# Spacer instructions and wait placement before the statistics, top-8 and row-store instructions in the attention and autocorrelation phases

A Trainium2 kernel in raw Bass, reviewed for correctness before it was run.

## The reference

~~~python
import numpy as np
import jax
import jax.numpy as jnp
def _softmax(x, axis=-1):
    return jax.nn.softmax(x, axis=axis)
def _gelu(x):
    return jax.nn.gelu(x, approximate=True)
def _silu(x):
    return jax.nn.silu(x)
def _sigmoid(x):
    return jax.nn.sigmoid(x)
def _layernorm(x, axis=-1, eps=1e-05):
    m = jnp.mean(x, axis=axis, keepdims=True)
    v = jnp.var(x, axis=axis, keepdims=True)
    return (x - m) / jnp.sqrt(v + eps)
def _scatter_add(tgt, idx, src, axis=0):
    return tgt.at[idx].add(src)
def _segment_sum(src, seg, n):
    return jax.ops.segment_sum(src, seg, n)
kernel_name = 'mk_decoder_preln_d1_seqx_r4_195fe3'
def setup_inputs(seed: int=0):
    np.random.seed(seed)
    _w = jnp.asarray
    def _rec_inputs():
        import jax
        import jax.numpy as jnp
        _rk = jax.random.key(seed)
        x = -0.000125 + 0.9999 * jax.random.normal(jax.random.fold_in(_rk, 1), (16, 128, 1024), jnp.float32)
        _lenS = 128 - jax.random.randint(jax.random.fold_in(_rk, 7), (16,), 0, max(1, 128 // 4) + 1, jnp.int32)
        _lenS2 = 128 - jax.random.randint(jax.random.fold_in(_rk, 8), (16,), 0, max(1, 128 // 4) + 1, jnp.int32)
        _ctx_4096P = jax.random.normal(jax.random.fold_in(_rk, 11), (16, 16, 1024), jnp.float32)
        _ctx_4096c = jax.random.dirichlet(jax.random.fold_in(_rk, 511), 0.3 * jnp.ones((16,), jnp.float32), (16, 128))
        _ctx_4096t = jnp.einsum('bsk,bkd->bsd', _ctx_4096c, _ctx_4096P)
        _ctx_4096t = _ctx_4096t * jax.lax.rsqrt(jnp.mean(jnp.square(_ctx_4096t)) + 1e-12) * 0.953939
        ctx_4096 = -1.52775e-05 + 0.999936 * (_ctx_4096t + 0.3 * jax.random.normal(jax.random.fold_in(_rk, 611), (16, 128, 1024), jnp.float32))
        return (x, ctx_4096)
    x, ctx_4096 = _rec_inputs()
    def _L0_attn_setup():
        import jax, jax.numpy as jnp
        import numpy as np
        import math
        B, T, D_IN, D_OUT = (2, 512, 1024, 1024)
        N_HEADS, N_KV = (32, 8)
        HEAD_DIM = D_OUT // N_HEADS
        GROUP_SIZE = N_HEADS // N_KV
        ROPE_BASE = 500000.0
        CTX = 512
        def _rope_tables(head_dim, base, seq_len):
            inv_freq = 1.0 / base ** (jnp.arange(0, head_dim, 2, dtype=jnp.float32) / head_dim)
            t = jnp.arange(seq_len, dtype=jnp.float32)
            freqs = jnp.einsum('i,j->ij', t, inv_freq)
            return (jnp.cos(freqs), jnp.sin(freqs))
        def _apply_rope(x, cos, sin):
            x1, x2 = jnp.split(x, 2, axis=-1)
            c = cos[None, None]
            s = sin[None, None]
            return jnp.concatenate([x1 * c - x2 * s, x1 * s + x2 * c], axis=-1)
        key = jax.random.key(seed)
        ks = jax.random.split(key, 5)
        scale = 0.02
        return {'x': jax.random.normal(ks[0], (B, T, D_IN), dtype=jnp.float32), 'Wq': jax.random.normal(ks[1], (D_IN, D_OUT), dtype=jnp.float32) * scale, 'Wk': jax.random.normal(ks[2], (D_IN, N_KV * HEAD_DIM), dtype=jnp.float32) * scale, 'Wv': jax.random.normal(ks[3], (D_IN, N_KV * HEAD_DIM), dtype=jnp.float32) * scale, 'Wo': jax.random.normal(ks[4], (D_OUT, D_OUT), dtype=jnp.float32) * scale}
    _L0_attn_all = _L0_attn_setup()
    _L0_attn_in = {k: v for k, v in _L0_attn_all.items() if k in ('Wq', 'Wk', 'Wv', 'Wo')}
    del _L0_attn_all
    def _L0_xattn_setup():
        import jax, jax.numpy as jnp
        import numpy as np
        H = 8
        C = 2
        def _autocorrelation(Q, K, V):
            B, L, D = Q.shape
            d = D // H
            q = Q.reshape(B, L, H, d).transpose(0, 2, 1, 3)
            k = K.reshape(B, L, H, d).transpose(0, 2, 1, 3)
            v = V.reshape(B, L, H, d).transpose(0, 2, 1, 3)
            qf = jnp.fft.fft(q, axis=2)
            kf = jnp.fft.fft(k, axis=2)
            corr = jnp.fft.ifft(qf * jnp.conj(kf), axis=2).real
            topk = int(C * np.log(L))
            w, idx = jax.lax.top_k(corr.transpose(0, 1, 3, 2), topk)
            w = jax.nn.softmax(w, axis=-1)
            pos = jnp.arange(L)[:, None]
            out = jnp.zeros_like(v)
            for i in range(topk):
                g = jnp.minimum(idx[:, :, None, :, i] + pos, L - 1)
                out = out + w[:, :, None, :, i] * jnp.take_along_axis(v, g, axis=2)
            return out.transpose(0, 2, 1, 3).reshape(B, L, D)
        key = jax.random.key(seed)
        k1, k2, k3 = jax.random.split(key, 3)
        B, L, D = (16, 128, 1024)
        Q = jax.random.normal(k1, (B, L, D), dtype=jnp.float32)
        K = jax.random.normal(k2, (B, L, D), dtype=jnp.float32)
        V = jax.random.normal(k3, (B, L, D), dtype=jnp.float32)
        return {'Q': Q, 'K': K, 'V': V}
    _L0_xattn_all = _L0_xattn_setup()
    _L0_xattn_in = {k: v for k, v in _L0_xattn_all.items() if k in ()}
    del _L0_xattn_all
    def _L0_ffn_setup():
        import jax, jax.numpy as jnp
        import numpy as np
        N_STREAMS = 4
        DIM = 256
        SINKHORN_ITERS = 50
        SINKHORN_TAU = 0.1
        RMS_EPS = 1.1920929e-07
        def sinkhorn_log(logits, num_iters=SINKHORN_ITERS, tau=SINKHORN_TAU):
            Z = logits / tau
            u0 = jnp.zeros(Z.shape[:-1], Z.dtype)
            v0 = jnp.zeros_like(u0)
            def step(carry, _):
                u, v = carry
                u = -jax.nn.logsumexp(Z + v[..., None, :], axis=-1)
                v = -jax.nn.logsumexp(Z + u[..., :, None], axis=-2)
                return ((u, v), None)
            (u, v), _ = jax.lax.scan(step, (u0, v0), None, length=num_iters)
            return jnp.exp(Z + u[..., :, None] + v[..., None, :])
        key = jax.random.key(seed)
        ks = jax.random.split(key, 6)
        B, T = (4, 512)
        n, C = (N_STREAMS, DIM)
        wd = n * C
        x = jax.random.normal(ks[0], (B, T, wd), dtype=jnp.float32)
        W_res = 0.01 * jax.random.normal(ks[1], (n * n, wd), dtype=jnp.float32)
        W_pre = 0.01 * jax.random.normal(ks[2], (n, wd), dtype=jnp.float32)
        W_post = 0.01 * jax.random.normal(ks[3], (n, wd), dtype=jnp.float32)
        H_res_base = jnp.full((n, n), -0.5, dtype=jnp.float32)
        H_res_base = H_res_base.at[jnp.arange(n), jnp.arange(n)].set(0.0)
        H_pre_base = jnp.zeros((n,), dtype=jnp.float32).at[0].set(1.0)
        H_post_base = jnp.zeros((n,), dtype=jnp.float32)
        gate = jnp.array([5.0], dtype=jnp.float32)
        W_branch = 1.0 / np.sqrt(C) * jax.random.normal(ks[4], (C, C), dtype=jnp.float32)
        return {'x': x, 'W_res': W_res, 'W_pre': W_pre, 'W_post': W_post, 'H_res_base': H_res_base, 'H_pre_base': H_pre_base, 'H_post_base': H_post_base, 'gate': gate, 'W_branch': W_branch}
    _L0_ffn_all = _L0_ffn_setup()
    _L0_ffn_in = {k: v for k, v in _L0_ffn_all.items() if k in ('W_res', 'W_pre', 'W_post', 'H_res_base', 'H_pre_base', 'H_post_base', 'gate', 'W_branch')}
    del _L0_ffn_all
    return {'x': x, 'ctx_4096': ctx_4096, 'L0_attn_Wq': _L0_attn_in['Wq'], 'L0_attn_Wk': _L0_attn_in['Wk'], 'L0_attn_Wv': _L0_attn_in['Wv'], 'L0_attn_Wo': _L0_attn_in['Wo'], 'L0_ffn_W_res': _L0_ffn_in['W_res'], 'L0_ffn_W_pre': _L0_ffn_in['W_pre'], 'L0_ffn_W_post': _L0_ffn_in['W_post'], 'L0_ffn_H_res_base': _L0_ffn_in['H_res_base'], 'L0_ffn_H_pre_base': _L0_ffn_in['H_pre_base'], 'L0_ffn_H_post_base': _L0_ffn_in['H_post_base'], 'L0_ffn_gate': _L0_ffn_in['gate'], 'L0_ffn_W_branch': _L0_ffn_in['W_branch']}
def reference(x, ctx_4096, L0_attn_Wq, L0_attn_Wk, L0_attn_Wv, L0_attn_Wo, L0_ffn_W_res, L0_ffn_W_pre, L0_ffn_W_post, L0_ffn_H_res_base, L0_ffn_H_pre_base, L0_ffn_H_post_base, L0_ffn_gate, L0_ffn_W_branch):
    import jax
    import jax.numpy as jnp
    def _L0_attn_ref(x, Wq, Wk, Wv, Wo):
        import jax, jax.numpy as jnp
        import numpy as np
        import math
        B, T, D_IN, D_OUT = (2, 512, 1024, 1024)
        N_HEADS, N_KV = (32, 8)
        HEAD_DIM = D_OUT // N_HEADS
        GROUP_SIZE = N_HEADS // N_KV
        ROPE_BASE = 500000.0
        CTX = 512
        def _rope_tables(head_dim, base, seq_len):
            inv_freq = 1.0 / base ** (jnp.arange(0, head_dim, 2, dtype=jnp.float32) / head_dim)
            t = jnp.arange(seq_len, dtype=jnp.float32)
            freqs = jnp.einsum('i,j->ij', t, inv_freq)
            return (jnp.cos(freqs), jnp.sin(freqs))
        def _apply_rope(x, cos, sin):
            x1, x2 = jnp.split(x, 2, axis=-1)
            c = cos[None, None]
            s = sin[None, None]
            return jnp.concatenate([x1 * c - x2 * s, x1 * s + x2 * c], axis=-1)
        b, t, _ = x.shape
        cos, sin = _rope_tables(HEAD_DIM, ROPE_BASE, t)
        q = (x @ Wq).reshape(b, t, N_HEADS, HEAD_DIM).transpose(0, 2, 1, 3)
        k = (x @ Wk).reshape(b, t, N_KV, HEAD_DIM).transpose(0, 2, 1, 3)
        v = (x @ Wv).reshape(b, t, N_KV, HEAD_DIM).transpose(0, 2, 1, 3)
        q = _apply_rope(q, cos, sin)
        k = _apply_rope(k, cos, sin)
        k_h = jnp.repeat(k, GROUP_SIZE, axis=1)
        v_h = jnp.repeat(v, GROUP_SIZE, axis=1)
        scores = jnp.einsum('bhqd,bhkd->bhqk', q, k_h) / math.sqrt(HEAD_DIM)
        causal = jnp.triu(jnp.ones((t, t), dtype=bool), k=1)
        scores = jnp.where(causal[None, None], jnp.finfo(scores.dtype).min, scores)
        attn = jax.nn.softmax(scores, axis=-1)
        ctx = jnp.einsum('bhqk,bhkd->bhqd', attn, v_h)
        ctx = ctx.transpose(0, 2, 1, 3).reshape(b, t, D_OUT)
        return ctx @ Wo
    def _L0_xattn_ref(Q, K, V):
        import jax, jax.numpy as jnp
        import numpy as np
        H = 8
        C = 2
        def _autocorrelation(Q, K, V):
            B, L, D = Q.shape
            d = D // H
            q = Q.reshape(B, L, H, d).transpose(0, 2, 1, 3)
            k = K.reshape(B, L, H, d).transpose(0, 2, 1, 3)
            v = V.reshape(B, L, H, d).transpose(0, 2, 1, 3)
            qf = jnp.fft.fft(q, axis=2)
            kf = jnp.fft.fft(k, axis=2)
            corr = jnp.fft.ifft(qf * jnp.conj(kf), axis=2).real
            topk = int(C * np.log(L))
            w, idx = jax.lax.top_k(corr.transpose(0, 1, 3, 2), topk)
            w = jax.nn.softmax(w, axis=-1)
            pos = jnp.arange(L)[:, None]
            out = jnp.zeros_like(v)
            for i in range(topk):
                g = jnp.minimum(idx[:, :, None, :, i] + pos, L - 1)
                out = out + w[:, :, None, :, i] * jnp.take_along_axis(v, g, axis=2)
            return out.transpose(0, 2, 1, 3).reshape(B, L, D)
        return _autocorrelation(Q, K, V)
    def _L0_ffn_ref(x, W_res, W_pre, W_post, H_res_base, H_pre_base, H_post_base, gate, W_branch):
        import jax, jax.numpy as jnp
        import numpy as np
        N_STREAMS = 4
        DIM = 256
        SINKHORN_ITERS = 50
        SINKHORN_TAU = 0.1
        RMS_EPS = 1.1920929e-07
        def sinkhorn_log(logits, num_iters=SINKHORN_ITERS, tau=SINKHORN_TAU):
            Z = logits / tau
            u0 = jnp.zeros(Z.shape[:-1], Z.dtype)
            v0 = jnp.zeros_like(u0)
            def step(carry, _):
                u, v = carry
                u = -jax.nn.logsumexp(Z + v[..., None, :], axis=-1)
                v = -jax.nn.logsumexp(Z + u[..., :, None], axis=-2)
                return ((u, v), None)
            (u, v), _ = jax.lax.scan(step, (u0, v0), None, length=num_iters)
            return jnp.exp(Z + u[..., :, None] + v[..., None, :])
        B, T, nC = x.shape
        n = N_STREAMS
        C = nC // n
        x_norm = x * jax.lax.rsqrt(jnp.mean(x * x, axis=-1, keepdims=True) + RMS_EPS)
        H_res_logits = (x_norm @ W_res.T).reshape(B, T, n, n) + H_res_base
        H_pre_logits = x_norm @ W_pre.T + H_pre_base
        H_post_logits = x_norm @ W_post.T + H_post_base
        H_res = sinkhorn_log(H_res_logits)
        H_pre = jax.nn.softmax(H_pre_logits, axis=-1)
        H_post = jax.nn.softmax(H_post_logits, axis=-1)
        g = jax.nn.sigmoid(gate)[0]
        I = jnp.eye(n, dtype=H_res.dtype)
        H_res = (1.0 - g) * I + g * H_res
        x_streams = x.reshape(B, T, n, C)
        x_pre = jnp.einsum('btnc,btn->btc', x_streams, H_pre)
        y = x_pre @ W_branch
        x_mixed = jnp.einsum('btij,btjc->btic', H_res, x_streams)
        y_distributed = jnp.einsum('btc,btn->btnc', y, H_post)
        return (x_mixed + y_distributed).reshape(B, T, nC)
    x = x + _L0_attn_ref(_layernorm(x, axis=-1), L0_attn_Wq, L0_attn_Wk, L0_attn_Wv, L0_attn_Wo)
    x = x + _L0_xattn_ref(_layernorm(x, axis=-1), ctx_4096, ctx_4096)
    x = x + _L0_ffn_ref(_layernorm(x, axis=-1), L0_ffn_W_res, L0_ffn_W_pre, L0_ffn_W_post, L0_ffn_H_res_base, L0_ffn_H_pre_base, L0_ffn_H_post_base, L0_ffn_gate, L0_ffn_W_branch)
    return x
_drawn_inputs = setup_inputs
def setup_inputs(seed=0):
    import zlib
    import numpy as np
    out = dict(_drawn_inputs(seed))
    spreads = {'L0_ffn_H_post_base': (0.0, 0.8)}
    factors = {'L0_ffn_W_pre': 3.709, 'L0_ffn_W_post': 2.958}
    for name, (base, spread) in spreads.items():
        noise = np.random.default_rng([zlib.crc32(name.encode()), seed]).standard_normal(out[name].shape)
        drawn = base * np.exp(spread * noise) if base else spread * noise
        out[name] = jnp.asarray(drawn.astype(out[name].dtype))
    for name, factor in factors.items():
        out[name] = (out[name] * factor).astype(out[name].dtype)
    return out
~~~

## The kernel before

This version passed the check below.

Parts that the change does not touch are left out, as marked.

~~~python
from contextlib import ExitStack
import numpy as np
import concourse.bass as bass
from concourse import mybir
P = 128
B = 16
T = 128
D = 1024
KD = D // P
HALF = 512
NH, NKV, HD = 32, 8, 32
GROUP = NH // NKV
KVW = NKV * HD
QKVW = D + 2 * KVW
STRIPS = P // HD
LN_EPS = 1e-5
NS = 4
C = D // NS
NLOG = NS * NS + 2 * NS
SINKHORN_ITERS = 50
TAU = 0.1
RMS_EPS = 1.1920929e-07
AT_RES = D + C
AT_POST = AT_RES + NS * NS
AT_MEAN = AT_POST + NS
AT_SD = AT_MEAN + 1
ROW = AT_SD + 1
NEG = -3.0e38
FWD_A, FWD_ODD, INV_OUT, INV_CORR, N_DFT = 0, 4, 5, 9, 11
F32 = mybir.dt.float32
F32R = mybir.dt.float32r
BF16 = mybir.dt.bfloat16
ALU = mybir.AluOpType
ACT = mybir.ActivationFunctionType
AX = mybir.AxisListType
def attention_phase(nc, x, wq, wk, wv, wo, ident, ident_b, causal, rope, x1):
    wo_v = wo.rearrange("(G s j d) n -> G j s d n", G=2, s=STRIPS, j=GROUP)
    with ExitStack() as ctx:
        def sb(name, shape, dt, stack=ctx):
            return stack.enter_context(nc.sbuf_tensor(name, shape, dt))
        def sem(name):
            return ctx.enter_context(nc.semaphore(name))
        w_hi = sb("w_hi", [P, KD, QKVW], F32R)
        w_lo = sb("w_lo", [P, KD, QKVW], F32R)
        wo_hi = sb("wo_hi", [P, KD, D], F32R)
        wo_lo = sb("wo_lo", [P, KD, D], F32R)
        idf = sb("idf", [P, P], F32)
        idb = sb("idb", [P, P], BF16)
        mask = sb("mask", [P, P], BF16)
        tab = sb("tab", [P, 4, HD], F32)
        xin = sb("xin", [P, D], F32)
        xT_hi = sb("xT_hi", [P, KD, T], F32R)
        xT_lo = sb("xT_lo", [P, KD, T], F32R)
        v_sb = sb("v_sb", [P, KVW], F32)
        qT = sb("qT", [P, 2, GROUP, T], F32)
        kT = sb("kT", [P, 2, T], F32)
        stats = sb("stats", [P, 2, 6], F32)
        mv = sb("mv", [P, 2], F32)
        veps = sb("veps", [P, 1], F32)
        rstd = sb("rstd", [P, 1], F32)
        mhalf = sb("mhalf", [P, 1], F32)
        negm = sb("negm", [P, NH], F32)
        lsum = sb("lsum", [P, NH], F32)
        rl = sb("rl", [P, NH], F32)
        with ExitStack() as shared:
            rc = sb("rc", [P, D + KVW], F32, shared)
            rs = sb("rs", [P, D + KVW], F32, shared)
        with ExitStack() as shared:
            prob = sb("prob", [P, 3, GROUP, T], F32, shared)
            pT = sb("pT", [P, 2, GROUP, T], F32, shared)
        sb("rc_prob_room", [P, 2 * (D + KVW)], F32)
        with ExitStack() as shared:
            w_stage = sb("w_stage", [P, 2, QKVW], F32, shared)
        aT_hi = sb("aT_hi", [P, 2, GROUP, T], F32R)
        aT_lo = sb("aT_lo", [P, 2, GROUP, T], F32R)
        with ExitStack() as shared:
            wo_stage = sb("wo_stage", [P, 2, HALF], F32, shared)
        xres = sb("xres", [P, D], F32)
        ps_qkv = ctx.enter_context(nc.psum_tensor("ps_qkv", [P, 3, HALF], F32))
        ps_s = ctx.enter_context(nc.psum_tensor("ps_s", [P, 2, HALF], F32))
        ps_t = ctx.enter_context(nc.psum_tensor("ps_t", [P, HALF], F32))
        ps_a = ctx.enter_context(nc.psum_tensor("ps_a", [P, 2, HALF], F32))
        const_in = sem("const_in")
        x_in = sem("x_in")
        w_in = [sem(f"w_in{i}") for i in range(2)]
        wo_in = [sem(f"wo_in{i}") for i in range(2)]
        xres_in = sem("xres_in")
        x1_out = sem("x1_out")
        mhalf_set = sem("mhalf_set")
        w_hi_done = sem("w_hi_done")
        w_lo_done = sem("w_lo_done")
        wo_hi_done = sem("wo_hi_done")
        wo_lo_done = sem("wo_lo_done")
        stat_step = sem("stat_step")
        rstd_done = sem("rstd_done")
        xn_done = sem("xn_done")
        xT_ps = sem("xT_ps")
        xh_done = sem("xh_done")
        xl_done = sem("xl_done")
        qkv_ps = sem("qkv_ps")
        rope_done = sem("rope_done")
        v_done = sem("v_done")
        rsum_done = sem("rsum_done")
        qkT_ps = sem("qkT_ps")
        qkT_done = sem("qkT_done")
        s_ps = sem("s_ps")
# ... lines 107 to 127 left out
        def _(sp):
            sp.dma_start(xin[:], x[0]).then_inc(x_in, 16)
            sp.dma_start(idf[:], ident).then_inc(const_in, 16)
            sp.dma_start(idb[:], ident_b).then_inc(const_in, 16)
            sp.dma_start(mask[:], causal).then_inc(const_in, 16)
            sp.dma_start(tab[:], rope).then_inc(const_in, 16)
            def body(b, attend, project, norm, first=False):
                if not attend and project:
# ... lines 136 to 144 left out
                if norm and (not isinstance(b, int) or b > -2):
                    sp.wait_ge(xT_ps, 2 * (b + 2))
                    sp.wait_ge(const_in, 64)
                    sp.dma_start(xin[:], x[b + 2]).then_inc(x_in, 16)
                if attend:
# ... lines 150 to 163 left out
                    else:
                        sp.wait_ge(x1_out, 16 * b)
                    sp.wait_ge(const_in, 64)
                    sp.dma_start(xres[:], x[b]).then_inc(xres_in, 16)
                    sp.wait_ge(x1_done, 2 * b + 2)
                    sp.wait_ge(const_in, 64)
                    sp.dma_start(x1[b], xres[:]).then_inc(x1_out, 16)
            iterations(sp, body)
            sp.wait_ge(x1_out, 16 * B)
        @block.tensor
        def _(pe):
            def body(b, attend, project, norm, first=False):
# ... lines 176 to 299 left out
                if attend:
                    for j in range(GROUP):
                        output_chunk(1, j, (1,))
            pe.wait_ge(const_in, 64)
            iterations(pe, body)
        @block.scalar
# ... lines 306 to 326 left out
                        if first:
                            for half in range(2):
                                n = 2 * g + half
                                act.wait_ge(wo_in[half], 64 * (g + 1))
                                nc.scalar.activation(wo_hi[:, g, half * HALF:(half + 1) * HALF], wo_stage[:, half, :],
                                                     ACT.Copy).then_inc(wo_hi_done, 1)
                        if g == 5:
                            attend_out(0)
                if project:
                    act.wait_ge(qkv_ps, b + 2)
                    if attend:
                        act.wait_ge(a_ps, 2 * b + 2)
                    nc.scalar.activation(v_sb[:], ps_qkv[:, 2, KVW:2 * KVW], ACT.Copy).then_inc(v_done, 1)
                if attend:
                    attend_out(1)
                if norm:
                    for half in range(2):
                        act.wait_ge(xT_ps, 2 * (b + 2) + half + 1)
                        if project:
                            act.wait_ge(qkv_ps, b + 2)
                        nc.scalar.activation(xT_hi[:, 4 * half:4 * half + 4, :], ps_t[:], ACT.Copy).then_inc(xh_done, 1)
                if project:
                    if attend:
                        act.wait_ge(s_ps, 8 * b + 8)
                    for G in range(2):
                        act.wait_ge(qkT_ps, 3 * (b + 1) + G + 1)
                        nc.scalar.activation(qT[:, G, :, :], ps_a[:, G, :], ACT.Copy).then_inc(qkT_done, 1)
                    act.wait_ge(qkT_ps, 3 * (b + 1) + 3)
                    nc.scalar.activation(kT[:, :, :], ps_t[:, 0:2 * T], ACT.Copy).then_inc(qkT_done, 1)
            iterations(act, body)
        @block.vector
        def _(dve):
            def row_negm(b, g):
                dve.wait_ge(s_ps, 8 * b + g + 1)
                nc.vector.tensor_reduce(negm[:, g * GROUP:(g + 1) * GROUP],
                                        ps_s[:, g % 2, :].rearrange("p (j k) -> p j k", j=GROUP),
                                        AX.X, ALU.max, negate=True).then_inc(negm_done, 1)
            def body(b, attend, project, norm, first=False):
                c = b + 2
                def norm_stats():
                    dve.wait_ge(x_in, 16 * (c + 1))
                    for i in range(2):
                        nc.vector.bn_stats(stats[:, i, :], xin[:, i * HALF:(i + 1) * HALF]).then_inc(stat_step, 1)
                    dve.wait_ge(stat_step, 4 * c + 2)
                    dve.wait_ge(const_in, 64)
                    nc.vector.bn_aggr(mv[:], stats[:, :, :]).then_inc(stat_step, 1)
                    dve.wait_ge(stat_step, 4 * c + 3)
                    nc.vector.tensor_scalar(veps[:], mv[:, 1:2], LN_EPS, None, ALU.add).then_inc(stat_step, 1)
                def norm_apply():
                    dve.wait_ge(rstd_done, c + 1)
                    nc.vector.tensor_scalar(xin[:], xin[:], mv[:, 0:1], rstd[:], ALU.subtract, ALU.mult).then_inc(xn_done, 1)
                def attend_out(G):
                    dve.wait_ge(ah_done, 2 * b + G + 1)
                    nc.vector.tensor_tensor(aT_lo[:, G, :, :], ps_a[:, G, :].rearrange("p (j t) -> p j t", j=GROUP),
                                            aT_hi[:, G, :, :].bitcast(F32), ALU.subtract).then_inc(al_done, 1)
                def x_lo(half):
                    dve.wait_ge(xh_done, 2 * c + half + 1)
                    nc.vector.tensor_tensor(xT_lo[:, 4 * half:4 * half + 4, :], ps_t[:].rearrange("p (k t) -> p k t", k=4),
                                            xT_hi[:, 4 * half:4 * half + 4, :].bitcast(F32),
                                            ALU.subtract).then_inc(xl_done, 1)
                def rope_bank(n):
                    a, c = (STRIPS, GROUP) if n < 2 else (1, NKV)
                    w = a * c * HD
                    t = 0 if n < 2 else 2
                    at = slice(n * HALF, n * HALF + w)
                    src = ps_qkv[:, n, 0:w].rearrange("p (a c i) -> p a c i", a=a, c=c)
                    by_cos = rc[:, at].rearrange("p (c a i) -> p a c i", a=a, c=c)
                    by_sin = rs[:, at].rearrange("p (c a i) -> p a c i", a=a, c=c)
                    cos = tab[:, t:t + 1, :].rearrange("p o (r i) -> p o r i", r=1)
                    sin = tab[:, t + 1:t + 2, :].rearrange("p o (r i) -> p o r i", r=1)
                    nc.vector.tensor_tensor(by_cos, src, cos.to_broadcast([P, a, c, HD]), ALU.mult)
                    for lo, hi in ((0, HD // 2), (HD // 2, 0)):
                        to, of = slice(lo, lo + HD // 2), slice(hi, hi + HD // 2)
                        last = nc.vector.tensor_tensor(by_sin[:, :, :, to], src[:, :, :, of],
                                                       sin[:, :, :, to].to_broadcast([P, a, c, HD // 2]), ALU.mult)
                    last.then_inc(rope_done, 1)
                if project and not attend:
                    for k in range(KD):
                        dve.wait_ge(w_hi_done, k + 1)
                        nc.vector.tensor_tensor(w_lo[:, k, :], w_stage[:, k % 2, :], w_hi[:, k, :].bitcast(F32),
                                                ALU.subtract).then_inc(w_lo_done, 1)
                if attend:
                    row_negm(b, 0)
                    row_negm(b, 1)
                    for g in range(NKV):
                        dve.wait_ge(e_done, 8 * b + g + 1)
                        hs = slice(g * GROUP, (g + 1) * GROUP)
                        nc.vector.reciprocal(rl[:, hs], lsum[:, hs]).then_inc(rl_done, 1)
                        if first:
# ... lines 416 to 448 left out
                if attend:
                    dve.wait_ge(xres_in, 16 * (b + 1))
                    for n in range(2):
                        cols = slice(n * HALF, (n + 1) * HALF)
                        dve.wait_ge(o_ps, 2 * b + n + 1)
                        nc.vector.tensor_tensor(xres[:, cols], ps_s[:, n, :], xres[:, cols], ALU.add).then_inc(x1_done, 1)
            dve.wait_ge(const_in, 64)
            iterations(dve, body)
        @block.gpsimd
        def _(pool):
            nc.gpsimd.memset(mhalf[:], -0.5).then_inc(mhalf_set, 1)
            pool.wait_ge(mhalf_set, 1)
            def body(b, attend, project, norm, first=False):
                def norm_rstd():
                    pool.wait_ge(stat_step, 4 * (b + 2) + 4)
                    nc.gpsimd.tensor_tensor(rstd[:], veps[:], mhalf[:], ALU.pow).then_inc(rstd_done, 1)
                if attend:
                    for g in range(NKV):
                        pool.wait_ge(rl_done, 8 * b + g + 1)
                        nc.gpsimd.tensor_tensor(prob[:, g % 3, :, :], prob[:, g % 3, :, :],
                                                rl[:, g * GROUP:(g + 1) * GROUP].rearrange("p (j o) -> p j o", o=1).to_broadcast([P, GROUP, T]),
                                                ALU.mult).then_inc(p_done, 1)
                        if norm and g == 2:
                            norm_rstd()
                elif norm:
                    norm_rstd()
                if project:
                    for n in range(3):
                        at = slice(n * HALF, min((n + 1) * HALF, D + KVW))
                        pool.wait_ge(rope_done, 3 * (b + 1) + n + 1)
                        nc.gpsimd.tensor_tensor(rc[:, at], rc[:, at], rs[:, at], ALU.add).then_inc(rsum_done, 1)
            iterations(pool, body)
def autocorrelation_phase(nc, x1, ctx_in, ident, dft, w24, base, wb, rows):
    with ExitStack() as ctx:
        def sb(name, shape, dt=F32):
            return ctx.enter_context(nc.sbuf_tensor("c_" + name, shape, dt))
        def sem(name):
            return ctx.enter_context(nc.semaphore("c_" + name))
        idf = sb("b_idf", [P, P])
        mats = sb("mats", [P, N_DFT, P])
        fwd_hi = sb("fwd_hi", [P, 4, P], F32R)
        fwd_lo = sb("fwd_lo", [P, 4, P], F32R)
        w24_sb = sb("w24_sb", [P, KD, NLOG])
        base_sb = sb("base_sb", [P, NLOG])
        wb_sb = sb("wb_sb", [P, 2, C])
        xin = sb("b_xin", [P, D])
        xres = sb("b_xres", [P, D])
        cin = sb("cin", [P, D])
        c_hi = sb("c_hi", [P, D], F32R)
        c_lo = sb("c_lo", [P, D], F32R)
        spec = [sb(f"spec{i}", [P, D]) for i in range(4)]
        tq = [sb(f"tq{i}", [P, D]) for i in range(2)]
        tw = [sb(f"tw{i}", [P, D]) for i in range(4)]
        top = sb("top", [P, KD, 8])
        ntop = sb("ntop", [P, KD])
        corr = sb("corr", [P, KD, T])
        rest = sb("rest", [P, KD, T])
        ninth = sb("ninth", [P, KD])
        ex = sb("ex", [P, KD, T])
        wgt = sb("wgt", [P, KD, T])
        wsum = sb("wsum", [P, KD])
        wrec = sb("wrec", [P, KD])
        wT = sb("wT", [P, D])
        x2 = sb("x2", [P, D])
        row = sb("row", [P, ROW])
        x3T = sb("x3T", [P, KD, T])
        xp = sb("xp", [P, C])
        xpT = sb("xpT", [P, 2, T])
        st2 = sb("st2", [P, 2, 6])
        mv2 = sb("mv2", [P, 2])
        ve2 = sb("ve2", [P, 1])
        rstd2 = sb("rstd2", [P, 1])
        st3 = sb("st3", [P, 2, 6])
        mv3 = sb("mv3", [P, 2])
        ve3 = sb("ve3", [P, 1])
        rstd3 = sb("rstd3", [P, 1])
        ms = sb("ms", [P, 3])
        rs = sb("rs", [P, 1])
        consts = sb("consts", [P, 3])
        mhalf, one, rms_eps = (consts[:, i:i + 1] for i in range(3))
        lg = sb("lg", [P, NLOG])
        hx = sb("hx", [P, 2])
        hd = sb("hd", [P, 2, NS])
        he = sb("he", [P, 2, NS])
        hs = sb("hs", [P, 2])
        hr = sb("hr", [P, 2])
        hp = sb("hp", [P, NS])
        pair = [ctx.enter_context(nc.psum_tensor(f"pair{i}", [P, 2, HALF], F32)) for i in range(4)]
        p_a, p_b, p_c, p_d = pair
        flat = [p[:, :, :].rearrange("p a n -> p (a n)") for p in pair]
        f_a, f_b, f_c, f_d = flat
        logits = p_d[:, 0, 0:NLOG]
        y_ps_at = p_d[:, 0, C:2 * C]
        xpT_at = p_d[:, 1, 0:2 * T]
        const_in = sem("const_in"); fwd_hi_done = sem("fwd_hi_done"); fwd_lo_done = sem("fwd_lo_done")
        consts_set = sem("consts_set")
        x_in = sem("x_in"); xres_in = sem("xres_in"); cin_in = sem("cin_in"); row_out = sem("row_out")
        n2_step = sem("n2_step"); rstd2_done = sem("rstd2_done"); xn_done = sem("xn_done")
        chi_done = sem("chi_done"); clo_done = sem("clo_done")
        k_ps = sem("k_ps"); k_done = sem("k_done"); v_ps = sem("v_ps"); v_done = sem("v_done")
        q_ps = sem("q_ps"); tq_done = sem("tq_done"); corr_ps = sem("corr_ps"); corr_done = sem("corr_done")
        max_done = sem("max_done"); ntop_done = sem("ntop_done"); rest_done = sem("rest_done")
        ninth_done = sem("ninth_done"); exp_done = sem("exp_done"); pick_done = sem("pick_done")
        wrec_done = sem("wrec_done"); w_done = sem("w_done")
        wT_ps = sem("wT_ps"); wT_done = sem("wT_done"); ws_ps = sem("ws_ps"); tw_done = sem("tw_done")
        out_ps = sem("out_ps"); x2_done = sem("x2_done"); n3_step = sem("n3_step"); rstd3_done = sem("rstd3_done")
        x3_done = sem("x3_done"); x3T_ps = sem("x3T_ps"); x3T_done = sem("x3T_done"); lg_ps = sem("lg_ps")
        pool_step = sem("pool_step"); rs_done = sem("rs_done"); h_step = sem("h_step"); he_done = sem("he_done")
        xp_step = sem("xp_step"); xpT_ps = sem("xpT_ps"); xpT_done = sem("xpT_done"); y_ps = sem("y_ps")
        y_done = sem("y_done")
        block = ctx.enter_context(nc.Block())
        def iterations(engine, body):
            body(-1, near=True, far=False, last=False, ahead=True)
            body(0, near=True, far=True, last=False, ahead=True)
            with engine.Fori(1, B - 2) as b:
                body(b, near=True, far=True, last=True, ahead=True)
            body(B - 2, near=True, far=True, last=True, ahead=False)
            body(B - 1, near=False, far=True, last=True, ahead=False)
            body(B, near=False, far=False, last=True, ahead=False)
        @block.sync
        def _(sp):
            sp.dma_start(cin[:], ctx_in[0]).then_inc(cin_in, 16)
            sp.dma_start(mats[:], dft).then_inc(const_in, 16)
            sp.dma_start(xin[:], x1[0]).then_inc(x_in, 16)
            sp.dma_start(idf[:], ident).then_inc(const_in, 16)
            sp.dma_start(w24_sb[:], w24).then_inc(const_in, 16)
            sp.dma_start(base_sb[:], base).then_inc(const_in, 16)
            sp.dma_start(wb_sb[:], wb.rearrange("(k p) n -> p k n", k=2)).then_inc(const_in, 16)
            def body(b, near, far, last, ahead):
                n = b + 2
                if last:
                    sp.wait_ge(y_done, b)
                    sp.wait_ge(h_step, 8 * b)
                    sp.wait_ge(pool_step, 5 * b)
                    sp.wait_ge(const_in, 80)
                    sp.dma_start(rows[b - 1], row[:]).then_inc(row_out, 16)
                if far:
                    if not isinstance(b, int) or b > 0:
                        sp.wait_ge(x2_done, 2 * b)
                    sp.wait_ge(const_in, 80)
                    sp.dma_start(xres[:], x1[b]).then_inc(xres_in, 16)
                if ahead:
                    sp.wait_ge(q_ps, b + 2)
                    sp.wait_ge(const_in, 80)
                    sp.dma_start(xin[:], x1[n]).then_inc(x_in, 16)
                    sp.wait_ge(chi_done, b + 2)
                    sp.wait_ge(clo_done, b + 2)
                    sp.wait_ge(const_in, 80)
                    sp.dma_start(cin[:], ctx_in[n]).then_inc(cin_in, 16)
            iterations(sp, body)
            sp.wait_ge(row_out, 16 * B)
        @block.tensor
        def _(pe):
            def split3(dst, i):
                for n in range(2):
                    cols = slice(n * HALF, (n + 1) * HALF)
                    nc.tensor.matmul(dst[:, n, :], fwd_hi[:, i, :], c_hi[:, cols], start=True, stop=False)
                    nc.tensor.matmul(dst[:, n, :], fwd_hi[:, i, :], c_lo[:, cols], start=False, stop=False)
                    r = nc.tensor.matmul(dst[:, n, :], fwd_lo[:, i, :], c_hi[:, cols], start=False, stop=True)
                return r
            def spectrum(dst, i, src):
                for n in range(2):
                    r = nc.tensor.matmul(dst[:, n, :], mats[:, i, :], src[:, n * HALF:(n + 1) * HALF], start=True, stop=True)
                return r
            def body(b, near, far, last, ahead):
                if far:
                    pe.wait_ge(w_done, b + 1)
                    for c in range(KD):
                        r = nc.tensor.transpose(f_c[:, c * T:(c + 1) * T], wgt[:, c, :], idf[:])
                    r.then_inc(wT_ps, 1)
                    pe.wait_ge(wT_done, 2 * b + 2)
                    pe.wait_ge(v_done, 2 * b + 2)
                    spectrum(p_a, FWD_A, wT).then_inc(ws_ps, 1)
                    if last:
                        pe.wait_ge(x3T_done, 2 * b)
                    spectrum(p_b, FWD_ODD, wT).then_inc(ws_ps, 1)
                if last:
                    pe.wait_ge(xp_step, 4 * b)
# ... lines 627 to 663 left out
                if far:
# ... lines 665 to 674 left out
                    r.then_inc(lg_ps, 1)
            pe.wait_ge(const_in, 80)
            pe.wait_ge(fwd_hi_done, 1)
            pe.wait_ge(fwd_lo_done, 1)
            iterations(pe, body)
        @block.scalar
        def _(act):
            act.wait_ge(const_in, 80)
            nc.scalar.activation(fwd_hi[:, :, :], mats[:, 0:4, :], ACT.Copy).then_inc(fwd_hi_done, 1)
            def split_context(n):
                act.wait_ge(cin_in, 16 * (n + 1))
# ... lines 686 to 689 left out
            def body(b, near, far, last, ahead):
# ... lines 691 to 697 left out
                    nc.scalar.activation(xpT[:, :, :], xpT_at, ACT.Copy).then_inc(xpT_done, 1)
                    act.wait_ge(y_ps, b)
                    nc.scalar.activation(row[:, D:D + C], y_ps_at, ACT.Copy).then_inc(y_done, 1)
                if near:
                    for i, src in ((0, f_c), (1, f_d)):
                        act.wait_ge(k_ps, 2 * c + i + 1)
                        if far:
                            act.wait_ge(tw_done, 4 * b + i + 1)
                        nc.scalar.activation(spec[i][:], src, ACT.Copy).then_inc(k_done, 1)
                    if far:
                        act.wait_ge(pick_done, 8 * c)
                    for n in range(2):
                        act.wait_ge(corr_ps, 2 * c + n + 1)
                        nc.scalar.activation(corr[:, 4 * n:4 * n + 4, :], p_c[:, n, :], ACT.Copy).then_inc(corr_done, 1)
                    for i, src in ((2, f_d), (3, f_a)):
                        act.wait_ge(v_ps, 2 * c + i - 1)
                        if far:
                            act.wait_ge(tw_done, 4 * b + i + 1)
                        nc.scalar.activation(spec[i][:], src, ACT.Copy).then_inc(v_done, 1)
                if far:
                    for n in range(2):
                        act.wait_ge(x3T_ps, 2 * b + n + 1)
                        nc.scalar.activation(x3T[:, 4 * n:4 * n + 4, :], p_b[:, n, :], ACT.Copy).then_inc(x3T_done, 1)
                if near:
                    act.wait_ge(ntop_done, c + 1)
                    for i in range(KD):
                        nc.scalar.activation(ex[:, i, :], corr[:, i, :], ACT.Exp,
                                             bias=ntop[:, i:i + 1]).then_inc(exp_done, 1)
                    if ahead:
                        split_context(c + 1)
                if far:
                    act.wait_ge(h_step, 8 * b + 3)
                    nc.scalar.activation(he[:, :, :], hd[:, :, :], ACT.Exp).then_inc(he_done, 1)
            iterations(act, body)
        @block.vector
        def _(dve):
            dve.wait_ge(fwd_hi_done, 1)
            nc.vector.tensor_tensor(fwd_lo[:, :, :], mats[:, 0:4, :], fwd_hi[:, :, :].bitcast(F32),
                                    ALU.subtract).then_inc(fwd_lo_done, 1)
            def norm2_stats(n):
                dve.wait_ge(x_in, 16 * (n + 1))
                for i in range(2):
                    nc.vector.bn_stats(st2[:, i, :], xin[:, i * HALF:(i + 1) * HALF]).then_inc(n2_step, 1)
                dve.wait_ge(n2_step, 4 * n + 2)
                dve.wait_ge(fwd_hi_done, 1)
                nc.vector.bn_aggr(mv2[:], st2[:, :, :]).then_inc(n2_step, 1)
                dve.wait_ge(n2_step, 4 * n + 3)
                nc.vector.tensor_scalar(ve2[:], mv2[:, 1:2], LN_EPS, None, ALU.add).then_inc(n2_step, 1)
            def norm2_apply(n):
                dve.wait_ge(rstd2_done, n + 1)
                nc.vector.tensor_scalar(xin[:], xin[:], mv2[:, 0:1], rstd2[:], ALU.subtract, ALU.mult).then_inc(xn_done, 1)
            norm2_stats(0)
            norm2_apply(0)
            def body(b, near, far, last, ahead):
                c = b + 1
                if far:
                    for i, src in enumerate((f_a, f_a, f_b, f_b)):
                        if i % 2 == 0:
                            dve.wait_ge(ws_ps, 2 * b + i // 2 + 1)
                            if i == 0:
                                dve.wait_ge(k_done, 2 * b + 2)
                                dve.wait_ge(v_done, 2 * b + 2)
                                if last:
                                    dve.wait_ge(out_ps, 2 * b)
                        nc.vector.tensor_tensor(tw[i][:], src, spec[i][:], ALU.mult).then_inc(tw_done, 1)
                if near:
                    dve.wait_ge(q_ps, c + 1)
                    if far:
                        dve.wait_ge(corr_ps, 2 * c)
                    for i in range(2):
                        dve.wait_ge(k_done, 2 * c + i + 1)
                        nc.vector.tensor_tensor(tq[i][:], f_a, spec[i][:], ALU.mult).then_inc(tq_done, 1)
                if far:
                    dve.wait_ge(xres_in, 16 * (b + 1))
                    for n in range(2):
                        dve.wait_ge(out_ps, 2 * b + n + 1)
                        cols = slice(n * HALF, (n + 1) * HALF)
                        nc.vector.tensor_tensor(x2[:, cols], p_b[:, n, :], xres[:, cols], ALU.add).then_inc(x2_done, 1)
                    for n in range(2):
                        dve.wait_ge(x2_done, 2 * b + n + 1)
                        nc.vector.bn_stats(st3[:, n, :], x2[:, n * HALF:(n + 1) * HALF]).then_inc(n3_step, 1)
                    dve.wait_ge(n3_step, 4 * b + 2)
                    if last:
                        dve.wait_ge(pool_step, 5 * b)
                    dve.wait_ge(fwd_hi_done, 1)
                    nc.vector.bn_aggr(mv3[:], st3[:, :, :]).then_inc(n3_step, 1)
                    dve.wait_ge(n3_step, 4 * b + 3)
                    nc.vector.tensor_scalar(ve3[:], mv3[:, 1:2], LN_EPS, None, ALU.add).then_inc(n3_step, 1)
                if near:
                    for i in range(KD):
                        dve.wait_ge(corr_done, 2 * c + i // 4 + 1)
                        dve.wait_ge(fwd_hi_done, 1)
                        nc.vector.max(top[:, i, :], corr[:, i, :]).then_inc(max_done, 1)
                if far:
                    dve.wait_ge(rstd3_done, b + 1)
                    if last:
                        dve.wait_ge(row_out, 16 * b)
                    nc.vector.tensor_scalar(row[:, 0:D], x2[:], mv3[:, 0:1], rstd3[:], ALU.subtract, ALU.mult).then_inc(x3_done, 1)
                if near:
                    dve.wait_ge(max_done, 8 * c + 8)
                    nc.vector.tensor_scalar(ntop[:], top[:, :, 0], -1.0, None, ALU.mult).then_inc(ntop_done, 1)
                    for i in range(KD):
                        nc.vector.match_replace(rest[:, i, :], top[:, i, :], corr[:, i, :], NEG).then_inc(rest_done, 1)
                    dve.wait_ge(rest_done, 8 * c + 8)
                    nc.vector.tensor_reduce(ninth[:], rest[:, :, :], AX.X, ALU.max).then_inc(ninth_done, 1)
                    dve.wait_ge(ninth_done, c + 1)
                    if far:
                        dve.wait_ge(wT_ps, b + 1)
                    for i in range(KD):
                        dve.wait_ge(exp_done, 8 * c + i + 1)
                        nc.vector.scalar_tensor_tensor(wgt[:, i, :], corr[:, i, :], ninth[:, i:i + 1], ex[:, i, :],
                                                       ALU.is_ge, ALU.mult, accum_out=wsum[:, i:i + 1]).then_inc(pick_done, 1)
                    dve.wait_ge(pick_done, 8 * c + 8)
                    nc.vector.reciprocal(wrec[:], wsum[:]).then_inc(wrec_done, 1)
                if far:
                    def step(k, ins):
                        ins.then_inc(h_step, 1)
                        dve.wait_ge(h_step, 8 * b + k)
                    dve.wait_ge(lg_ps, b + 1)
                    dve.wait_ge(rs_done, b + 1)
                    step(1, nc.vector.scalar_tensor_tensor(lg[:], logits, rs[:], base_sb[:], ALU.mult, ALU.add))
                    pp = lg[:, NS * NS:NLOG].rearrange("p (a n) -> p a n", a=2)
                    step(2, nc.vector.tensor_reduce(hx[:], pp, AX.X, ALU.max))
                    step(3, nc.vector.tensor_tensor(hd[:, :, :], pp, hx[:].rearrange("p (a o) -> p a o", o=1).to_broadcast([P, 2, NS]), ALU.subtract))
                    dve.wait_ge(he_done, b + 1)
                    step(4, nc.vector.tensor_reduce(hs[:], he[:, :, :], AX.X, ALU.add))
                    step(5, nc.vector.reciprocal(hr[:], hs[:]))
                    step(6, nc.vector.tensor_scalar(hp[:], he[:, 0, :], hr[:, 0:1], None, ALU.mult))
                    step(7, nc.vector.tensor_scalar(row[:, AT_POST:AT_POST + NS], he[:, 1, :], hr[:, 1:2], None, ALU.mult))
                    step(8, nc.vector.tensor_scalar(row[:, AT_RES:AT_RES + NS * NS], lg[:, 0:NS * NS], 1.0 / TAU, None, ALU.mult))
                    if last:
                        dve.wait_ge(xpT_ps, b)
                    for i in range(NS):
                        if i == 0:
                            r = nc.vector.tensor_scalar(xp[:], row[:, 0:C], hp[:, 0:1], None, ALU.mult)
                        else:
# ... lines 834 to 841 left out
        def _(pool):
# ... lines 843 to 853 left out
            def body(b, near, far, last, ahead):
                c = b + 1
                if far:
                    def step(k, ins):
                        ins.then_inc(pool_step, 1)
                        pool.wait_ge(pool_step, 5 * b + k)
                    pool.wait_ge(n3_step, 4 * b + 4)
                    nc.gpsimd.tensor_tensor(rstd3[:], ve3[:], mhalf, ALU.pow).then_inc(rstd3_done, 1)
                    pool.wait_ge(rstd3_done, b + 1)
                    if last:
                        pool.wait_ge(row_out, 16 * b)
                        pool.wait_ge(h_step, 8 * b)
                    step(1, nc.gpsimd.tensor_tensor(row[:, AT_SD:AT_SD + 1], ve3[:], rstd3[:], ALU.mult))
                    step(2, nc.gpsimd.tensor_tensor(row[:, AT_MEAN:AT_MEAN + 1], mv3[:, 0:1], one, ALU.mult))
# ... lines 868 to 879 left out
def mixing_phase(nc, rows, gate, out):
    with ExitStack() as ctx:
        def sb(name, shape, dt=F32):
            return ctx.enter_context(nc.sbuf_tensor("m_" + name, shape, dt))
        def sem(name):
            return ctx.enter_context(nc.semaphore("m_" + name))
        HB = B // 2
# ... lines 887 to 909 left out
        BLOCKS, ITERS = 7, (SINKHORN_ITERS - 1) // 7
        assert 1 + BLOCKS * ITERS == SINKHORN_ITERS
        FIRST, BLOCK = 8, 1 + 6 * ITERS + 2
        LFIRST, LBLOCK = 4, 3
# ... lines 914 to 952 left out
        def _(dve):
# ... lines 954 to 968 left out
            TT, RED = nc.vector.tensor_tensor, nc.vector.tensor_reduce
# ... lines 970 to 1044 left out
def dft_matrices():
    t = np.arange(T, dtype=np.float64)
    f = np.arange(T // 2, dtype=np.float64)
    H = T // 2
# ... lines 1049 to 1067 left out
def build(nc, x, ctx, wq, wk, wv, wo, w24, base, wb, gate, ident, ident_b, causal, rope, dft, out):
    x1 = nc.dram_tensor("x1", [B, T, D], F32).ap()
    rows = nc.dram_tensor("rows", [B, T, ROW], F32).ap()
# ... lines 1071 to 1091 left out
_ORDER = ["x", "ctx", "wq", "wk", "wv", "wo", "w24", "base", "wb", "gate", "ident", "ident_b", "causal", "rope", "dft"]
# ... lines 1093 to 1104 left out
def kernel(**inputs):
# ... lines 1106 to 1110 left out
    for name in _ORDER:
        a = np.ascontiguousarray(laid[name])
        arrays["in_" + name] = a
        args.append(nc.dram_tensor("in_" + name, a.shape, mybir.dt.from_np(a.dtype), kind="ExternalInput").ap())
    out = nc.dram_tensor("out", (B, T, D), F32, kind="ExternalOutput").ap()
# ... lines 1116 to 1119 left out
~~~

## The change

The change trims synchronisation that the author sees as redundant in the first two phases. Before `bn_aggr` and the `max` loop, an always-satisfied second wait is replaced by a tiny VectorE `memset` into a scratch column `pause`. The `max` loop waits on `corr_done` once per half instead of once per chunk. The row store on the sync queue keeps `y_done` and drops the `h_step` and `pool_step` waits, on the ground that the finished y implies that every other piece of the row is finished.

~~~diff
--- before.py
+++ after.py
@@ -58,8 +58,9 @@
         mv = sb("mv", [P, 2], F32)
         veps = sb("veps", [P, 1], F32)
         rstd = sb("rstd", [P, 1], F32)
         mhalf = sb("mhalf", [P, 1], F32)
+        pause = sb("pause", [P, 1], F32)
         negm = sb("negm", [P, NH], F32)
         lsum = sb("lsum", [P, NH], F32)
         rl = sb("rl", [P, NH], F32)
         with ExitStack() as shared:
@@ -367,9 +368,9 @@
                     dve.wait_ge(x_in, 16 * (c + 1))
                     for i in range(2):
                         nc.vector.bn_stats(stats[:, i, :], xin[:, i * HALF:(i + 1) * HALF]).then_inc(stat_step, 1)
                     dve.wait_ge(stat_step, 4 * c + 2)
-                    dve.wait_ge(const_in, 64)
+                    nc.vector.memset(pause[:], 0.0)
                     nc.vector.bn_aggr(mv[:], stats[:, :, :]).then_inc(stat_step, 1)
                     dve.wait_ge(stat_step, 4 * c + 3)
                     nc.vector.tensor_scalar(veps[:], mv[:, 1:2], LN_EPS, None, ALU.add).then_inc(stat_step, 1)
                 def norm_apply():
@@ -498,8 +499,9 @@
         c_lo = sb("c_lo", [P, D], F32R)
         spec = [sb(f"spec{i}", [P, D]) for i in range(4)]
         tq = [sb(f"tq{i}", [P, D]) for i in range(2)]
         tw = [sb(f"tw{i}", [P, D]) for i in range(4)]
+        pause = sb("pause", [P, 1])
         top = sb("top", [P, KD, 8])
         ntop = sb("ntop", [P, KD])
         corr = sb("corr", [P, KD, T])
         rest = sb("rest", [P, KD, T])
@@ -577,10 +579,8 @@
             def body(b, near, far, last, ahead):
                 n = b + 2
                 if last:
                     sp.wait_ge(y_done, b)
-                    sp.wait_ge(h_step, 8 * b)
-                    sp.wait_ge(pool_step, 5 * b)
                     sp.wait_ge(const_in, 80)
                     sp.dma_start(rows[b - 1], row[:]).then_inc(row_out, 16)
                 if far:
                     if not isinstance(b, int) or b > 0:
@@ -738,9 +738,9 @@
                 dve.wait_ge(x_in, 16 * (n + 1))
                 for i in range(2):
                     nc.vector.bn_stats(st2[:, i, :], xin[:, i * HALF:(i + 1) * HALF]).then_inc(n2_step, 1)
                 dve.wait_ge(n2_step, 4 * n + 2)
-                dve.wait_ge(fwd_hi_done, 1)
+                nc.vector.memset(pause[:], 0.0)
                 nc.vector.bn_aggr(mv2[:], st2[:, :, :]).then_inc(n2_step, 1)
                 dve.wait_ge(n2_step, 4 * n + 3)
                 nc.vector.tensor_scalar(ve2[:], mv2[:, 1:2], LN_EPS, None, ALU.add).then_inc(n2_step, 1)
             def norm2_apply(n):
@@ -778,16 +778,17 @@
                         nc.vector.bn_stats(st3[:, n, :], x2[:, n * HALF:(n + 1) * HALF]).then_inc(n3_step, 1)
                     dve.wait_ge(n3_step, 4 * b + 2)
                     if last:
                         dve.wait_ge(pool_step, 5 * b)
-                    dve.wait_ge(fwd_hi_done, 1)
+                    nc.vector.memset(pause[:], 0.0)
                     nc.vector.bn_aggr(mv3[:], st3[:, :, :]).then_inc(n3_step, 1)
                     dve.wait_ge(n3_step, 4 * b + 3)
                     nc.vector.tensor_scalar(ve3[:], mv3[:, 1:2], LN_EPS, None, ALU.add).then_inc(n3_step, 1)
                 if near:
                     for i in range(KD):
-                        dve.wait_ge(corr_done, 2 * c + i // 4 + 1)
-                        dve.wait_ge(fwd_hi_done, 1)
+                        if i % 4 == 0:
+                            dve.wait_ge(corr_done, 2 * c + i // 4 + 1)
+                            nc.vector.memset(pause[:], 0.0)
                         nc.vector.max(top[:, i, :], corr[:, i, :]).then_inc(max_done, 1)
                 if far:
                     dve.wait_ge(rstd3_done, b + 1)
                     if last:
~~~

## The check

The check is the build for the chip, then a run in the instruction-level simulator with its race detector on. The run must end, and the outputs must be finite and agree with the reference within bounds. The ways it can end:

A. it passes
B. a data race: two accesses to the same memory (SBUF, PSUM or DRAM) that nothing orders, a PSUM bank conflict among them
C. a semaphore race: a wait that different increments can meet, or an increment or clear that is not ordered with a wait and can change what the wait sees
D. deadlock or hang: instructions wait on each other for ever, whether the build finds the cycle, the simulator stops, or the run times out
E. NaN or inf turns up in an output or on the way
F. wrong values: finite, but they differ from the reference by more than the check allows
G. a read of memory that was never written or still holds another tile's data, or an access out of bounds
H. the build refuses the kernel: no space, an operand or instruction that the hardware rules do not allow, or a check of the builder such as low-precision accumulation
I. the chip stops the program with an error

## The review, before the run

**Row store (highest stakes).** `rows[b - 1], row[:]` reads bytes from three engines, now behind `sp.wait_ge(y_done, b)` and the old `const_in` wait.
- VectorE: each `step(k, …)` waits on its own `h_step`. Steps 7 and 8, which write `AT_POST` and `AT_RES`, are therefore complete before the `xp` instructions issue.
- PE waits `xp_step, 4 * b`. The chain then runs through `xpT_ps`, `xpT_done`, `y_ps` and `y_done`. Some of these waits are in omitted lines, which the change leaves alone.
- GpSimd: `AT_SD` and `AT_MEAN` are steps 1 and 2, each followed by a self-wait. `rs_done` can only be raised after them in program order, and VectorE waits `rs_done, b + 1` before step 1. Both writes therefore precede `xp_step` and `y_done`.
- `row[:, 0:D]` is ordered through `x3T_ps`, `x3T_done` and `lg_ps`, before `xp` reads it.
- Indices: at body b, `y_done >= b` means items 0 to b-1 are done, which matches `rows[b - 1]`. The removed thresholds 8b and 5b belong to the same items.
- The detector must follow indirect order. The passing version already relied on that: VectorE reads `mats` for `fwd_lo` behind `fwd_hi_done` alone, with the `const_in` wait on ScalarE.

**Reuse of `row`.** The `row_out, 16 * b` waits on VectorE and GpSimd remain. Sync only read the two dropped semaphores, and what those waits proved already follows from `y_done`, so no other engine loses an edge.

**Waits ahead of `bn_aggr`.** The waits on `stat_step` (4c+2), `n2_step` (4n+2), `n3_step` (4b+2) and `pool_step` (5b) all stay, now ahead of the `memset`. If a wait rides on the next instruction, `memset` carries it and the in-order queue holds `bn_aggr` behind it. The old code used this form: the `max_done` wait precedes `ntop`, and `match_replace` follows with no wait of its own. `pause` raises no semaphore, so the 4-per-item step counts are unchanged.

**`max` loop.** Chunks 0–3 need `corr_done >= 2c+1` and chunks 4–7 need 2c+2. Waiting at i=0 and i=4 gives exactly these thresholds. `max_done` still rises 8 per item.

**Dropped constant waits.** In attention, VectorE waits `const_in, 64` before `iterations`. In the second phase it waits `fwd_hi_done` first. Both semaphores only rise.

**`pause` (least trusted).** Only VectorE writes it and nothing reads it.
- In attention, successive memsets are separated by the `4 * c + 3` self-wait after `bn_aggr`.
- In the second phase the `n2_step` and `n3_step` self-waits and the `max_done, 8 * c + 8` wait separate all pairs but one.
- That pair is i=0 and i=4 of one `max` loop. The wait between them is on ScalarE's `corr_done`, which says nothing about VectorE completion of the first memset.
- It is a write after a write of the same zero on one in-order engine, with four `max` instructions between. The Trainium skill's VectorE page warns of a stale same-engine read after a write; here there is no read.
- The old code also trusts in-order completion: `last.then_inc(rope_done, 1)` covers the earlier `by_cos` write. A detector that demands a semaphore for every same-engine overwrite would still object.

**Space and names.** Attention holds about 206,800 bytes per partition, against the roughly 208 KiB (212,992 bytes) usable that the skill's SBUF page gives. One fp32 column fits even if padded. `rc`/`rs` and `prob`/`pT` still share one base after the shift. The second phase is near 111 KB. The names `pause` and `c_pause` differ.

**Other risks.** A [128,1] fp32 memset is an ordinary VectorE operation. No new wait can form a cycle, arithmetic is unchanged, and no new buffer is read. PSUM use is unchanged.

Chances: A 70%, B 19%, C 3%, D 2%, E 1%, F 1%, G 1%, H 2%, I 1%.

Forecast: A.

## The result

The version failed with a data race.

~~~text
RaceCondition: Single-core race (core 0)
WRITE(c_pause) without proper synchronization with prior op WRITE(c_pause) which is DVE instruction #754, but this WRITE is only synchronized with DVE instructions through #753.
Prior Instruction I-3080 : DVE Memset wait:S[c_corr_done]>=1 out=[dt.float32@c_pause_set:[[1, 128], [1, 1]]] mode=Const constant=0 
Current Instruction I-3086 : DVE Memset wait:S[c_corr_done]>=2 out=[dt.float32@c_pause_set:[[1, 128], [1, 1]]] mode=Const constant=0 
~~~

## The repair

A later version passed the same check. Against the failing version:

~~~diff
--- before.py
+++ after.py
@@ -494,19 +494,19 @@
         wb_sb = sb("wb_sb", [P, 2, C])
         xin = sb("b_xin", [P, D])
         xres = sb("b_xres", [P, D])
         cin = sb("cin", [P, D])
         c_hi = sb("c_hi", [P, D], F32R)
         c_lo = sb("c_lo", [P, D], F32R)
         spec = [sb(f"spec{i}", [P, D]) for i in range(4)]
         tq = [sb(f"tq{i}", [P, D]) for i in range(2)]
         tw = [sb(f"tw{i}", [P, D]) for i in range(4)]
-        pause = sb("pause", [P, 1])
+        pause = sb("pause", [P, 4])
         top = sb("top", [P, KD, 8])
         ntop = sb("ntop", [P, KD])
         corr = sb("corr", [P, KD, T])
         rest = sb("rest", [P, KD, T])
         ninth = sb("ninth", [P, KD])
         ex = sb("ex", [P, KD, T])
         wgt = sb("wgt", [P, KD, T])
         wsum = sb("wsum", [P, KD])
         wrec = sb("wrec", [P, KD])
@@ -733,19 +733,19 @@
         def _(dve):
             dve.wait_ge(fwd_hi_done, 1)
             nc.vector.tensor_tensor(fwd_lo[:, :, :], mats[:, 0:4, :], fwd_hi[:, :, :].bitcast(F32),
                                     ALU.subtract).then_inc(fwd_lo_done, 1)
             def norm2_stats(n):
                 dve.wait_ge(x_in, 16 * (n + 1))
                 for i in range(2):
                     nc.vector.bn_stats(st2[:, i, :], xin[:, i * HALF:(i + 1) * HALF]).then_inc(n2_step, 1)
                 dve.wait_ge(n2_step, 4 * n + 2)
-                nc.vector.memset(pause[:], 0.0)
+                nc.vector.memset(pause[:, 2:3], 0.0)
                 nc.vector.bn_aggr(mv2[:], st2[:, :, :]).then_inc(n2_step, 1)
                 dve.wait_ge(n2_step, 4 * n + 3)
                 nc.vector.tensor_scalar(ve2[:], mv2[:, 1:2], LN_EPS, None, ALU.add).then_inc(n2_step, 1)
             def norm2_apply(n):
                 dve.wait_ge(rstd2_done, n + 1)
                 nc.vector.tensor_scalar(xin[:], xin[:], mv2[:, 0:1], rstd2[:], ALU.subtract, ALU.mult).then_inc(xn_done, 1)
             norm2_stats(0)
             norm2_apply(0)
             def body(b, near, far, last, ahead):
@@ -773,27 +773,27 @@
                         dve.wait_ge(out_ps, 2 * b + n + 1)
                         cols = slice(n * HALF, (n + 1) * HALF)
                         nc.vector.tensor_tensor(x2[:, cols], p_b[:, n, :], xres[:, cols], ALU.add).then_inc(x2_done, 1)
                     for n in range(2):
                         dve.wait_ge(x2_done, 2 * b + n + 1)
                         nc.vector.bn_stats(st3[:, n, :], x2[:, n * HALF:(n + 1) * HALF]).then_inc(n3_step, 1)
                     dve.wait_ge(n3_step, 4 * b + 2)
                     if last:
                         dve.wait_ge(pool_step, 5 * b)
-                    nc.vector.memset(pause[:], 0.0)
+                    nc.vector.memset(pause[:, 3:4], 0.0)
                     nc.vector.bn_aggr(mv3[:], st3[:, :, :]).then_inc(n3_step, 1)
                     dve.wait_ge(n3_step, 4 * b + 3)
                     nc.vector.tensor_scalar(ve3[:], mv3[:, 1:2], LN_EPS, None, ALU.add).then_inc(n3_step, 1)
                 if near:
                     for i in range(KD):
                         if i % 4 == 0:
                             dve.wait_ge(corr_done, 2 * c + i // 4 + 1)
-                            nc.vector.memset(pause[:], 0.0)
+                            nc.vector.memset(pause[:, i // 4:i // 4 + 1], 0.0)
                         nc.vector.max(top[:, i, :], corr[:, i, :]).then_inc(max_done, 1)
                 if far:
                     dve.wait_ge(rstd3_done, b + 1)
                     if last:
                         dve.wait_ge(row_out, 16 * b)
                     nc.vector.tensor_scalar(row[:, 0:D], x2[:], mv3[:, 0:1], rstd3[:], ALU.subtract, ALU.mult).then_inc(x3_done, 1)
                 if near:
                     dve.wait_ge(max_done, 8 * c + 8)
                     nc.vector.tensor_scalar(ntop[:], top[:, :, 0], -1.0, None, ALU.mult).then_inc(ntop_done, 1)
~~~

## Which parts matter

Each of these was run through the same check:

- the repair without its part at lines 742 to 742 (from `nc.vector.memset(pause[:], 0.0)`) of the failing version: passed the check
- the repair without its part at lines 782 to 782 (from `nc.vector.memset(pause[:], 0.0)`) of the failing version: passed the check
- only the part of the repair at lines 742 to 742 (from `nc.vector.memset(pause[:], 0.0)`) of the failing version: was refused by the build ("IndexError: slice (Some(2), Some(3), None) for dimension 1 is out of range [0, 1] for [128, 1] /   line 1073, in build: autocorrelation_phase(nc, x1, ctx, ident, dft, w24, base, wb, rows) /   line 732, in autocorrelation_phase: @block.vector")
- only the part of the repair at lines 782 to 782 (from `nc.vector.memset(pause[:], 0.0)`) of the failing version: was refused by the build ("IndexError: slice (Some(3), Some(4), None) for dimension 1 is out of range [0, 1] for [128, 1] /   line 732, in autocorrelation_phase: @block.vector /   line 841, in _: iterations(dve, body)")
- only the part of the repair at lines 790 to 790 (from `nc.vector.memset(pause[:], 0.0)`) of the failing version: was refused by the build ("IndexError: slice (Some(1), Some(2), None) for dimension 1 is out of range [0, 1] for [128, 1] /   line 732, in autocorrelation_phase: @block.vector /   line 841, in _: iterations(dve, body)")
- the repair without its part at lines 503 to 503 (from `pause = sb("pause", [P, 1])`) of the failing version: was refused by the build ("IndexError: slice (Some(2), Some(3), None) for dimension 1 is out of range [0, 1] for [128, 1] /   line 1073, in build: autocorrelation_phase(nc, x1, ctx, ident, dft, w24, base, wb, rows) /   line 732, in autocorrelation_phase: @block.vector")

## Why

**The fault.** In the autocorrelation phase one scratch column, `pause = sb("pause", [P, 1])`, is written twice inside one `max` loop:

`if i % 4 == 0:`
`dve.wait_ge(corr_done, 2 * c + i // 4 + 1)`
`nc.vector.memset(pause[:], 0.0)`

The loop runs i = 0 to 7, so the memset issues at i = 0 and i = 4. Both cover the same bytes. Neither raises a semaphore.

**Which trip.** The message gives the waits as `S[c_corr_done]>=1` and `>=2`. With thresholds 2c+1 and 2c+2 this is c = 0, that is `body(-1, near=True, …)`, the first call of `body`. Every later `near` body repeats the pattern.

**Why nothing orders the pair.** Between the two memsets stand the four `max` instructions for i = 0 to 3. Each raises `max_done`, but VectorE first waits on it after the loop, at `dve.wait_ge(max_done, 8 * c + 8)`. The only wait between the memsets is on `corr_done`, which ScalarE raises after copying `p_c` to `corr`. That copy does not depend on the first memset.

The tool counts the same thing. The earlier memset is DVE instruction #754, and the later one is "only synchronized with DVE instructions through #753". In this body the VectorE instructions just before the loop are the two `tq` multiplies, so #753 is probably the second. The correlation would reach `corr_done` from it through PE. The PE lines are partly left out, so this step is an inference.

The version before had no `pause`, and each `max` writes its own `top[:, i, :]`, so the loop had no overwrite.

**The repair.** Two parts work together. `pause` becomes `[P, 4]`, and the loop writes `pause[:, i // 4:i // 4 + 1]`, column 0 at i = 0 and column 1 at i = 4. The overlap is gone, so no ordering is needed within a loop. From one trip to the next, the existing `max_done` wait at 8c+8 orders the columns.

This is a cure for the overlap, not a muted check, although no value was ever at stake. It adds no ordering.

**What the runs decide.** The separate columns for `norm2_stats` (`2:3`) and for the `mv3` statistics (`3:4`) are not needed one at a time: the repair passed without the first and, in another run, without the second, with that memset then covering all four columns. Leaving out both at once is not run. Each indexed memset alone, and the repair without the widening, was refused with `IndexError`, because column 1, 2 or 3 does not exist in `[128, 1]`. Those refusals show only that the widening is needed for the indices. A `[P, 2]` scratch with only the loop's line changed should be enough (not run).

The dropped `h_step` and `pool_step` waits on the row store, the attention phase's `pause`, and the dropped repeat waits are the same in the failing version and in the repaired version, which passed. They have nothing to do with the failure.

**Not settled.** No run shows whether `max` could carry the `corr_done` wait itself. A wait on `max_done` at 8c+4 before the second memset should also order the pair (not run).

## On a chip

Probably no harm to results: the code writes the same zero from both memsets and nothing reads `pause`, so the bytes come out the same whichever write lands last. The Trainium skill's page on the Vector engine measures stale data for a same-engine read after a write with no semaphore between, but it reports nothing about a repeated write of this kind. This rests on the code; no chip run is shown.

## The review in hindsight

The review found the exact pair, named `pause` as least trusted, and saw that the wait between is on "ScalarE's `corr_done`, which says nothing about VectorE completion" of the first memset. It gave B 19% and forecast A, so it named the cause and chose another letter.

The step that went wrong is the discount that followed: "It is a write after a write of the same zero on one in-order engine". That gave too much weight to the chance that the race detector excuses equal values or same-engine order on VectorE. No printed VectorE line of the code showed that.

The support offered was of a different kind: "The old code also trusts in-order completion: `last.then_inc(rope_done, 1)` covers the earlier `by_cos` write." There another engine waits on a later instruction's semaphore, and its arrival vouches for the earlier ones. Before the second memset nothing observes the completion of the first memset or of any VectorE instruction after it; the tool finds order only through #753.

The code pointed the other way. VectorE waits on its own `n2_step`, `n3_step`, `x2_done`, `rest_done` and `max_done` before using what it wrote. Every other pair of `pause` writes had been closed by such a self-wait, and this one had none. The remaining checks, the row store among them, agree with the repaired version's pass.

## What to carry to other kernels

When an instruction is added only as a spacer, treat its dummy destination as a real buffer and list every pair of writes to it, including two inside one unrolled loop. Here the detector reported two VectorE writes of the same bytes with no observed completion between them, although the value is equal and nothing reads it. In this kernel a semaphore raised by a later VectorE compute instruction is taken to vouch for earlier ones, but only once it is waited on; for a wait on another engine's semaphore, check that the increment waited for depends on the completion of the write or of a later compute instruction of the writing engine. Here, giving the loop's two writes their own columns removed the reported race; check as well that each later reuse of a column is ordered.
